# A change to a kernel

A Trainium2 kernel in raw Bass. Each change is traced through the code before it is run; then its result is given, and at the end why.

## The inputs

From the reference program:

~~~python
kernel_name = 'mk_prb_d1_jaxref_r4_b561d4'
_drawn_inputs = setup_inputs
def setup_inputs(seed: int=0):
    np.random.seed(seed)
    _w = jnp.asarray
    def _L0_attn_setup():
        import jax, jax.numpy as jnp
        import numpy as np
        D_MODEL = 512
        NUM_HEADS = 16
        DK = D_MODEL // NUM_HEADS
        key = jax.random.key(seed)
        kx, kq, kk, kv, ko = jax.random.split(key, 5)
        s = 1.0 / np.sqrt(D_MODEL)
        return {'x': jax.random.normal(kx, (4, 512, D_MODEL), dtype=jnp.float32), 'Wq': jax.random.normal(kq, (D_MODEL, D_MODEL), dtype=jnp.float32) * s, 'Wk': jax.random.normal(kk, (D_MODEL, D_MODEL), dtype=jnp.float32) * s, 'Wv': jax.random.normal(kv, (D_MODEL, D_MODEL), dtype=jnp.float32) * s, 'Wo': jax.random.normal(ko, (D_MODEL, D_MODEL), dtype=jnp.float32) * s}
    _L0_attn_in = _L0_attn_setup()
    def _L0_ffn_setup():
        import jax, jax.numpy as jnp
        import numpy as np
        B, S, H, I = (1, 64, 512, 1536)
        def _quantized_matmul(x, w, scale):
            wq = w.astype(jnp.float8_e4m3fn).astype(x.dtype)
            y = jnp.einsum('bsi,io->bso', x, wq)
            return y * scale
        key = jax.random.key(seed)
        ks = jax.random.split(key, 7)
        return {'x': jax.random.normal(ks[0], (B, S, H), dtype=jnp.float32), 'gate_w': jax.random.normal(ks[1], (H, I), dtype=jnp.float32) * 0.02, 'up_w': jax.random.normal(ks[2], (H, I), dtype=jnp.float32) * 0.02, 'down_w': jax.random.normal(ks[3], (I, H), dtype=jnp.float32) * 0.02, 'gate_scale': jax.random.uniform(ks[4], (I,), dtype=jnp.float32, minval=0.5, maxval=1.5), 'up_scale': jax.random.uniform(ks[5], (I,), dtype=jnp.float32, minval=0.5, maxval=1.5), 'down_scale': jax.random.uniform(ks[6], (H,), dtype=jnp.float32, minval=0.5, maxval=1.5)}
    _L0_ffn_in = _L0_ffn_setup()
    _d = {'L0_attn_x': _L0_attn_in['x'], 'L0_attn_Wq': _L0_attn_in['Wq'], 'L0_attn_Wk': _L0_attn_in['Wk'], 'L0_attn_Wv': _L0_attn_in['Wv'], 'L0_attn_Wo': _L0_attn_in['Wo'], 'L0_ffn_gate_w': _L0_ffn_in['gate_w'], 'L0_ffn_up_w': _L0_ffn_in['up_w'], 'L0_ffn_down_w': _L0_ffn_in['down_w'], 'L0_ffn_gate_scale': _L0_ffn_in['gate_scale'], 'L0_ffn_up_scale': _L0_ffn_in['up_scale'], 'L0_ffn_down_scale': _L0_ffn_in['down_scale']}
    _x0 = _d['L0_attn_x']
    _d['L0_attn_x'] = jax.random.normal(jax.random.fold_in(jax.random.key(seed), 1), (4, 1024, 512), dtype=_x0.dtype)
    del _x0
    return _d
def setup_inputs(seed=0):
    import zlib
    import numpy as np
    out = dict(_drawn_inputs(seed))
    spreads = {}
    factors = {}
    for name, (base, spread) in spreads.items():
        noise = np.random.default_rng([zlib.crc32(name.encode()), seed]).standard_normal(out[name].shape)
        drawn = base * np.exp(spread * noise) if base else spread * noise
        out[name] = jnp.asarray(drawn.astype(out[name].dtype))
    for name, factor in factors.items():
        out[name] = (out[name] * factor).astype(out[name].dtype)
    return out
~~~

## The kernel

This version passes the check below. Parts that the changes do not touch are left out, as marked.

~~~python
from contextlib import ExitStack
import concourse.bass as bass
from concourse import mybir
F32 = mybir.dt.float32
F16 = mybir.dt.float16
BF16 = mybir.dt.bfloat16
I32 = mybir.dt.int32
U32 = mybir.dt.uint32
ALU = mybir.AluOpType
ACT = mybir.ActivationFunctionType
AX = mybir.AxisListType
ds = bass.ds
P = 128
B, S, D = 4, 1024, 512
H, DK = 16, 32
INNER = 1536
KC = D // P
FC = INNER // P
NH = B * H
# ... lines 20 to 22 left out
QB = S // P
VE = 2 * DK + 2
VN = 2 * DK + 1
HI, LO = 0, 1
TERMS = ((HI, HI), (HI, LO), (LO, HI))
# ... lines 28 to 34 left out
HEADS_PER_IT = 4
NIT = NH // HEADS_PER_IT
LAG = S // (2 * P)
FT = 2 * P
# ... lines 39 to 55 left out
ROWS = (6, 7)
# ... lines 57 to 59 left out
NM, NE = len(M_UNITS), len(E_UNITS)
UNIT_WIDTH = [sum(w for _, _, w in pieces) for pieces in E_UNITS]
# ... lines 62 to 74 left out
POOL_LOW = (1, 2, 4)
DVE_LOW = tuple(u for u in range(NE) if u not in POOL_LOW)
RING = 5
# ... lines 78 to 90 left out
PV_STEP = {1: (0, 1), 2: (2,), 3: (3,), 5: (7,), 6: (6,), 7: (5,), 8: (4,)}
FIRST_ROW, LAST_ROW = (0, 7), (3, 4)
ROW_STEP = {6: 0, 15: 1, 24: 2, 32: 3}
DOWN_STEP = {0: [(0, 0), (0, 1)], 1: [(0, 2)], 2: [(0, 3)], 3: [(0, 4)], 4: [(0, 5)],
             9: [(1, 0), (1, 1)], 10: [(1, 2)], 11: [(1, 3)], 12: [(1, 4)], 13: [(1, 5)]}
DOWN_PIECES = 6
ADD_DOWN_STEP = {5: 0, 14: 1}
GATE_STEP = {4: 0, 6: 1, 8: 2, 14: 3, 16: 4, 18: 5, 22: 6, 23: 7, 25: 8, 27: 9, 31: 10, 33: 11}
UP_STEP = {5: 0, 7: 1, 13: 2, 15: 3, 17: 4, 18: 5, 22: 6, 24: 7, 26: 8, 27: 9, 31: 10, 34: 11}
TANH_STEP = {k + 1: f for k, f in UP_STEP.items()}
SWIGLU_STEP = {k + 2: f for k, f in UP_STEP.items()}
FUSE_STEP = {**{k + 3: f // 2 for k, f in UP_STEP.items() if f > 1 and f % 2 == 1}, 15: 0}
# ... lines 103 to 108 stand in the diff
    if k + STEPS in table and it > 0:
        found.append((table[k + STEPS], it - 1))
    return found
def of_head(table, n, u):
    found = [(table[u], n)] if u in table else []
    if u + U in table and n > 0:
        found.append((table[u + U], n - 1))
    return found
def wait(eng, sem, value):
    if value > 0:
        eng.wait_ge(sem, value)
class Rows:
    pass
def load_head(sp, rows, n, i):
    for dst, dram, parts in ((rows.q_st[i], rows.q_dram, (HI, LO, HI)), (rows.k_st[i], rows.k_dram, (HI, HI, LO))):
        for r, w in enumerate(parts):
            sp.dma_start(dst[r * DK:(r + 1) * DK, :], dram[w, ds(n, 1)].rearrange("a d t -> (a d) t")
# ... lines 126 to 132 left out
def maxima_scores(nc, pe, rows, banks, m, i, units):
    part = slice(0, 3 * DK)
    for u in units:
        blk, k0, w = M_UNITS[u]
        wait(pe, rows.m_red, NM * m + u + 1 - len(banks))
        nc.tensor.matmul(banks[u % len(banks)][:, 0:w], rows.q_st[i][part, blk * P:(blk + 1) * P],
                         rows.k_st[i][part, k0:k0 + w], start=True, stop=True).then_inc(rows.m_mm, 1)
def row_maxima(nc, dve, rows, banks, m, par, units):
    mx = rows.mx[par]
    for u in units:
# ... lines 143 to 148 left out
        src = banks[u % len(banks)][:, 0:w]
        at = mx[:, i:i + 1]
        if k0 + w == (i + 1) * P:
# ... lines 152 to 154 left out
            ins = nc.vector.tensor_tensor_reduce(
                out=rows.junk[u % 2][:, 0:w], in0=src, in1=rows.mask[:, 512 - w:512], scale=1.0,
                scalar=at if k0 else MASKED, op0=ALU.add, op1=ALU.max, accum_out=at)
        else:
            dve.wait_ge(rows.m_mm, NM * m + u + 1)
            ins = nc.vector.tensor_reduce(at, src, AX.X, ALU.max)
# ... lines 161 to 172 left out
def turn_maxima(nc, pe, rows, misc, ident, m):
    pe.wait_ge(rows.m_lo, m + 1)
    nc.tensor.transpose(misc[0:2 * MB, 0:P // 2].bitcast(F16), rows.m_part[:, :], ident[:, :]).then_inc(rows.mt_mm, 1)
def copy_row(nc, dve, rows, misc, m, i, last_use):
    dve.wait_ge(rows.mt_mm, m + 1)
    wait(dve, rows.row_loaded[(i + 2) % 4], 16 * last_use)
    nc.vector.tensor_copy(rows.m_row[i % 2][:, :], misc[0:2 * MB, 0:P // 2].bitcast(F16)).then_inc(rows.mt_copied, 1)
def prepare(nc, x, weights, ffn, scales, xn_dram, keep, rows, bank):
    wo_t, wg8, wu8, wd8, ident, s_exp, s_neg, c_out, half_gs, c_ff, ds_row = (
        keep[n] for n in ("wo_t", "wg8", "wu8", "wd8", "ident", "s_exp", "s_neg", "c_out", "half_gs", "c_ff", "ds_row"))
# ... lines 183 to 186 left out
    DCOL = D // NT
# ... lines 188 to 190 left out
    with ExitStack() as ctx:
        def sb(name, shape, dt):
            return ctx.enter_context(nc.sbuf_tensor(name, shape, dt))
        def sem(name):
            return ctx.enter_context(nc.semaphore(name))
        w_raw = [keep["shared"][:, :].rearrange("p (k d) -> p k d", k=KC)]
        w_raw += [sb(f"w_raw{m}", [P, KC, D], F32) for m in (1, 2)]
        w_part = [sb(f"w_part{i}", [P, 2, KC, D], F16) for i in range(2)]
        w_t = [sb(f"w_t{m}", [P, 2, KC, D], F16) for m in range(3)] + [wo_t]
        w_max = sb("w_max", [P, 4], F32)
        room = keep["res"][:, :, :].rearrange("p a d -> p (a d)")
        v_st = room[:, 0:H * NB * VE // 2].bitcast(F16).rearrange("p (h k e) -> p h k e", h=H, k=NB)
# ... lines 203 to 208 left out
        x_in = sb("x_in", [P, NB, D], F32)
        xn = sb("xn", [P, NB, D], F32)
        x_part = sb("x_part", [P, 2, KC, NB, P], F16)
        x_t = [sb(f"x_t{i}", [P, 2, KC, TILE], F16) for i in range(2)]
# ... lines 213 to 218 left out
        qk_st = [sb(f"qk_st{i}", [P, 2, TILE], F16) for i in range(8)]
# ... lines 220 to 274 left out
        early_banks = (bank[0], bank[1], bank[6], bank[7])
        @block.sync
        def _(sp):
# ... lines 278 to 292 left out
            def tile(t, par):
# ... lines 294 to 303 left out
                for c in range(8):
                    if (t, c) in HEADS_LOADED:
                        n = HEADS_LOADED[t, c]
                        for i in (0, KC):
# ... lines 308 to 314 left out
                    if (t, c) == (NT - 1, 5):
# ... lines 316 to 318 left out
                        sp.dma_start(keep["shared"][:, 0:KC * FT].bitcast(F16).rearrange("p (k t) -> p k t", t=FT),
                                     xn_dram[0:1].rearrange("a p w k t -> p (a w k) t")).then_inc(keep["xt_loaded"], 16)
                    dst = (q_dram if c < 4 else k_dram).rearrange(
                        "w (b c a) d (u t) -> b u c (a d) w t", b=B, c=KC, u=2)
                    sp.wait_ge(lo_done, 12 * t + c + 1)
                    sp.dma_start(dst[ds(t // 2, 1), ds(t % 2, 1), c % 4].rearrange("b u p w t -> p (b u w) t"),
# ... lines 325 to 340 left out
        def _(pool):
            nc.gpsimd.memset(ones[:, :], 1.0).then_inc(ones_ready, 1)
            nc.gpsimd.memset(ident[:, :], 0.0).then_inc(ident_zero, 1)
            pool.wait_ge(ident_zero, 1)
            nc.gpsimd.affine_select(out=ident[:, :], in_=ident[:, :], compare_op=ALU.not_equal, fill=1.0, base=0,
# ... lines 346 to 367 left out
            def x_low(t):
                pool.wait_ge(xhi_done, t + 1)
                pool.wait_ge(xt_mm, 4)
                wait(pool, x_turned[LO], 16 * (t - 1))
                for i in range(NB):
                    last = nc.gpsimd.tensor_tensor(x_part[:, LO, :, i, :], xn[:, i, :].rearrange("p (k f) -> p k f", f=P),
                                                   x_part[:, HI, :, i, :], ALU.subtract)
# ... lines 375 to 380 left out
        def wmax_bank(m):
            return bank[(2, 0, 5, 0)[m]][:, 0:P]
        def pair_of_pieces(n):
            return bank[(0, 1, 6, 7)[n]][:, :].bitcast(F16).rearrange("p (k o) -> p k o", k=2)
        @block.scalar
        def _(act):
            def x_high(t):
                act.wait_ge(xn_done, t + 1)
                wait(act, xt_mm, 4 * min(t, 1))
                wait(act, x_turned[HI], 16 * (t - 1))
                wait(act, xlo_done, t)
                nc.scalar.copy(x_part[:, HI, :, :, :].rearrange("p k i f -> p i k f"),
                               xn[:, :, :].rearrange("p i (k f) -> p i k f", f=P)).then_inc(xhi_done, 1)
            def copy_weights(m):
                for n in (0, 2):
                    act.wait_ge(wt_mm, 4 * m + n + 1)
                    nc.scalar.copy(w_t[m][:, n // 2, 0:2, :], pair_of_pieces(n)).then_inc(wt_act, 1)
            def weights_high(m):
                act.wait_ge(winv_done, m + 1)
                wait(act, wt_mm, 4 * (m - 1))
                nc.scalar.activation(w_part[m % 2][:, HI, :, :], w_raw[m % 3][:, :, :], ACT.Copy,
                                     scale=w_inv[:, m:m + 1]).then_inc(w_hi_done, 1)
            def copy_first_x():
                for n in (0, 2):
                    act.wait_ge(xt_mm, n + 1)
                    nc.scalar.copy(x_t[0][:, n // 2, 0:2, :], pair_of_pieces(n)).then_inc(xt_act, 1)
# ... lines 407 to 415 left out
            def load_scales():
# ... lines 417 to 420 left out
                act.dma_start(ds_row[:, :], down_s.rearrange("(a d) -> a d", a=1).broadcast_to([P, D])).then_inc(
# ... lines 422 to 433 left out
            def tile(t, par):
                for c in range(12):
# ... lines 436 to 440 left out
                    if c < 8:
                        wait(act, qk_stored[c], 16 * t)
                        nc.scalar.copy(qk_st[c][:, HI, :], bank[2 + c % 4][:, :]).then_inc(hi_done, 1)
                    else:
                        wait(act, v_stored, 16 * t)
                        nc.scalar.copy(v_st[:, :, c - 8, DK:2 * DK],
                                       bank[2 + c % 4][:, :].rearrange("p (h d) -> p h d", d=DK)).then_inc(hi_done, 1)
# ... lines 448 to 459 left out
        def _(dve):
# ... lines 461 to 488 left out
            def weights_max(m):
# ... lines 490 to 502 left out
                nc.vector.tensor_scalar(spread[:, m, :], ident[:, :], w_pow[:, at], None,
# ... lines 504 to 511 left out
            def weights_low(m):
                dve.wait_ge(w_hi_done, m + 1)
                nc.vector.scalar_tensor_tensor(w_part[m % 2][:, LO, :, :].rearrange("p c k -> p (c k)"),
                                               w_raw[m % 3][:, :, :].rearrange("p c k -> p (c k)"), w_inv[:, m:m + 1],
                                               w_part[m % 2][:, HI, :, :].rearrange("p c k -> p (c k)"),
# ... lines 517 to 523 left out
            def first_x_low():
                dve.wait_ge(xhi_done, 1)
                nc.vector.tensor_tensor(x_part[:, LO, :, :, :].rearrange("p k i f -> p i k f"),
                                        xn[:, :, :].rearrange("p i (k f) -> p i k f", f=P),
                                        x_part[:, HI, :, :, :].rearrange("p k i f -> p i k f"),
# ... lines 529 to 543 left out
            def magnitude(p):
                i, t = FF_PARTS[p]
                part = raw_part(i)
                dve.wait_ge(ffw_loaded[i], 16 * (t + 1))
                if i < 2:
                    nc.vector.tensor_reduce(ff_max[:, i, ds(t, 1)], part, AX.X, ALU.max,
                                            apply_absolute_value=True)
                wait(dve, rounded, p)
                nc.vector.tensor_scalar(cmag[:, :].bitcast(U32), part.bitcast(U32), EXP_BITS, None,
# ... lines 553 to 561 left out
            def take_step_off(p):
                i, t = FF_PARTS[p]
                dve.wait_ge(round_link, 3 * p + 3)
                mag, part = cmag[:, :], raw_part(i)
                if i < 2:
                    dst = (wg8, wu8)[i][:, :, :].rearrange("p k (h f) -> p (k h) f", h=2)[:, t, :]
                else:
                    dst = wd8[:, :, t * DCOL:(t + 1) * DCOL]
                    mag, part = mag.rearrange("p (c o) -> p c o", c=FC), part.rearrange("p (c o) -> p c o", c=FC)
                nc.vector.scalar_tensor_tensor(dst, mag, -1.5 * 2.0 ** -99, part, ALU.mult, ALU.add
                                               ).then_inc(rounded, 1)
            def feed_forward_maxima():
# ... lines 574 to 581 left out
                for i in range(4):
                    last = nc.vector.tensor_scalar(spread[:, i, :], ident[:, :], ff4g[:, i:i + 1], None, ALU.mult)
                last.then_inc(ffspread, 1)
            def feed_forward_factors():
                dve.wait_ge(ffmax_mm, 1)
                step(nc.vector.tensor_reduce(ff4g[:, :], bank[0][:, :].rearrange("p (n q) -> p n q", q=P), AX.X,
                                             ALU.max), 7)
                step(nc.vector.tensor_scalar(bound[:, 0:2], ff4g[:, 0:2], 2.0 ** -9, 1.125 * D, ALU.add, ALU.mult), 8)
# ... lines 590 to 623 left out
            def tile(t, par):
                plan = plan_of(t)
                for c in range(12):
# ... lines 627 to 632 left out
                    src = bank[2 + c % 4][:, :]
                    if c < 8:
                        nc.vector.tensor_tensor(qk_st[c][:, LO, :], src, qk_st[c][:, HI, :],
                                                ALU.subtract).then_inc(lo_done, 1)
                    else:
                        at = v_st[:, :, c - 8, :]
                        nc.vector.tensor_tensor(at[:, :, 0:DK], src.rearrange("p (h d) -> p h d", d=DK),
# ... lines 640 to 664 left out
                    if t >= NT - 2:
# ... lines 666 to 669 left out
                        if head == 1 and c == 1:
                            copy_row(nc, dve, rows, bank[7], 0, 0, 0)
            over_tiles(tile)
        @block.tensor
        def _(pe):
            def fill(n, block, signal):
                dst = pair_of_pieces(n)
                for k in range(2):
                    for i in range(4):
                        kc = 2 * (n % 2) + k
                        mm = nc.tensor.transpose(dst[:, k, i * P:(i + 1) * P],
                                                 block(n // 2, i, kc), ident[:, :])
                mm.then_inc(signal, 1)
            def turn_weights(m):
                for n in range(4):
# ... lines 685 to 689 left out
                    fill(n, lambda w, i, kc: w_part[m % 2][:, w, i, kc * P:(kc + 1) * P], wt_mm)
            def turn_first_x():
                for n in range(4):
                    pe.wait_ge(xhi_done if n < 2 else xlo_done, 1)
                    pe.wait_ge(wt_act if n % 2 == 0 else wt_dve, 1 + n // 2)
                    fill(n, lambda w, i, kc: x_part[:, w, kc, i, :], xt_mm)
# ... lines 696 to 698 left out
            def spread_ff_maxima():
                pe.wait_ge(rows.m_red, NM + (NM - 1) // len(early_banks) * len(early_banks) + 1)
                pe.wait_ge(ffspread, 1)
                nc.tensor.matmul(bank[0][:, :], ones[:, :], spread[:, :, :].rearrange("p n q -> p (n q)"), start=True,
# ... lines 703 to 708 left out
            def tile(t, par):
                for c in range(12):
# ... lines 711 to 724 left out
                    for wp, xp in TERMS:
                        for kc in range(KC):
                            if c < 8:
                                o = c % 4
                                lhs, rhs = w_t[c // 4][:, wp, kc, o * P:(o + 1) * P], x_t[par][:, xp, kc, :]
                            else:
                                i = c - 8
                                lhs, rhs = x_t[par][:, xp, kc, i * P:(i + 1) * P], w_t[2][:, wp, kc, :]
                            mm = nc.tensor.matmul(bank[2 + c % 4][:, :], lhs, rhs, start=first,
                                                  stop=((wp, xp) == TERMS[-1] and kc == KC - 1))
                            first = False
                    mm.then_inc(proj_mm, 1)
# ... lines 737 to 740 left out
                    if t >= NT - 2:
# ... lines 742 to 746 left out
                        if head == 1 and c == 0:
                            turn_maxima(nc, pe, rows, bank[7], ident, 0)
# ... lines 749 to 752 left out
def attend(nc, x, out, xn_dram, keep, rows, pair, bank):
    wo_t, wg8, wu8, wd8, ident, s_exp, s_neg, c_out, half_gs, c_ff, ds_row = (
        keep[n] for n in ("wo_t", "wg8", "wu8", "wd8", "ident", "s_exp", "s_neg", "c_out", "half_gs", "c_ff", "ds_row"))
    x_v = x.rearrange("b (i p) d -> (b i) p d", p=P)
    out_v = out.rearrange("b (i p) d -> (b i) p d", p=P)
    with ExitStack() as ctx:
        def sb(name, shape, dt):
            return ctx.enter_context(nc.sbuf_tensor(name, shape, dt))
        def sem(name):
            return ctx.enter_context(nc.semaphore(name))
        rows.q_st.append(sb("q_st3", [3 * DK + 2, S], F16))
        rows.k_st.append(sb("k_st3", [3 * DK + 2, S], F16))
        for i in (2, 3):
            rows.v_sb.append(sb(f"v_sb{i}", [P, QB, VE], F16))
        q_st, k_st, v_sb = rows.q_st, rows.k_st, rows.v_sb
        p32 = [sb(f"p32_{i}", [P, 512], F32) for i in range(RING)]
        probs = [sb(f"probs{i}", [P, 2, sum(UNIT_WIDTH)], F16) for i in range(2)]
        row32 = [sb(f"row32_{i}", [P, (ROWS[i] + 1) * P], F32) for i in range(2)]
        row16 = [sb(f"row16_{i}", [P, 2 * (ROWS[i] + 1) * P], F16) for i in range(2)]
        p_t = sb("p_t", [P, PT_SIZE], F16)
# ... lines 773 to 778 left out
        attn = sb("attn", [P, 2, QB, D], F32)
        a_part = sb("a_part", [P, 2, D], F16)
        a_t = sb("a_t", [P, 2, KC, P], F16)
        xt = keep["shared"][:, 0:KC * FT].bitcast(F16).rearrange("p (w k t) -> p w k t", w=2, k=KC)
# ... lines 783 to 785 left out
        fuse = sb("fuse", [P, 2, FC, FT], F16)
        ff_out = sb("ff_out", [P, D], F32)
        res = keep["res"]
        o_sb = [keep["shared"][:, KC * FT + i * D:KC * FT + (i + 1) * D] for i in range(2)]
        st_bank, m_bank = bank[0:2], bank[2:4]
        o_bank, ff_bank, misc = bank[4], bank[5:7], bank[7]
# ... lines 792 to 802 left out
        p_lo_dve = sem("p_lo_dve")
        p_lo_pool = sem("p_lo_pool")
# ... lines 805 to 808 left out
        row_exp = sem("row_exp")
# ... lines 810 to 812 left out
        row_turned = [sem(f"row_turned{i}") for i in range(2)]
        pv_mm = sem("pv_mm")
        o_link = sem("o_link")
        o_done = sem("o_done")
        ff_mm = sem("ff_mm")
        tanh_done = sem("tanh_done")
        ga_done = sem("ga_done")
        fu_done = sem("fu_done")
        fuse_hi = sem("fuse_hi")
        fuse_lo = sem("fuse_lo")
        down_mm = sem("down_mm")
        dn_link = sem("dn_link")
# ... lines 825 to 833 stand in the diff
        def fuse_pair(part, p):
            return fuse[:, part, 2 * p:2 * p + 2, :].rearrange("p f t -> p (f t)")
        def over_iterations(step):
            for it in range(NIT):
                step(it, it >= LAG)
        def take_low(eng, ops, units, u, n, signal):
            if u not in units:
                return
            e, at = NE * n + u, slice(u * 512, u * 512 + UNIT_WIDTH[u])
            eng.wait_ge(p_hi, e + 1)
            ops.tensor_tensor(probs[n % 2][:, LO, at], p32[e % RING][:, 0:UNIT_WIDTH[u]], probs[n % 2][:, HI, at],
# ... lines 845 to 856 stand in the diff
        def _(sp):
            def load_tile(t):
                sp.dma_start(xt[:, :, :, :].rearrange("p w k t -> p (w k) t"),
                             xn_dram[ds(t, 1)].rearrange("a p w k t -> p (a w k) t")).then_inc(xt_loaded, 16)
            for i in range(2):
                sp.sem_inc(out_stored[i], 16)
            def turn_row(n, r):
                sp.wait_ge(row_lo, 2 * n + r + 1)
                wait(sp, row_used, 2 * n - r)
                w = 2 * row_width(r)
                sp.dma_start_transpose(p_t[:, PT_AT[r]:PT_AT[r] + w].rearrange("p (b t) -> p b t", t=P),
                                       row16[r][:, :]).then_inc(row_turned[r], 16)
            def iteration(it, with_out):
                for s in range(HEADS_PER_IT):
                    n = 4 * it + s
                    if n + 3 < NH:
                        wait(sp, e_mm, NE * n)
                        load_head(sp, rows, n + 3, (s + 3) % 4)
                    if n + 2 < NH:
                        wait(sp, pv_mm, 2 * (n - 1))
                        load_v(sp, rows, n + 2, (s + 2) % 4)
                    if with_out and s in (1, 2):
                        turn_attention(s - 1, it - LAG)
                    if with_out and s in (2, 3):
                        store_out(2 * (it - LAG) + s - 2, s - 2, it - LAG)
# ... lines 882 to 885 left out
                    if n + 1 < NH:
                        store_row(sp, rows, (s + 1) % 4, n + 2)
                    for r in range(2):
                        turn_row(n, r)
                    if s == 3 and it < NIT - 1:
                        sp.wait_ge(ff_mm, FC * (it + 1))
                        load_tile(it + 1)
            def turn_attention(i, r):
                sp.wait_ge(split_done, 2 * r + i + 1)
                wait(sp, op_mm, 2 * r + i)
                sp.dma_start_transpose(a_t[:, :, :, :].rearrange("p w k t -> p (w k) t"),
                                       a_part[:, :, :].rearrange("p w d -> p (w d)")).then_inc(turned, 16)
            def store_out(b, i, r):
# ... lines 899 to 907 stand in the diff
            for i in range(4):
                sp.wait_ge(q_loaded[i], 96 * NIT)
                sp.wait_ge(v_loaded[i], 16 * NIT)
                sp.wait_ge(row_loaded[i], 16 * NIT)
            sp.wait_ge(xt_loaded, 16 * NIT)
            sp.wait_ge(turned, 16 * 2 * (NIT - LAG))
        @block.gpsimd
        def _(pool):
            pool.sem_inc(res_done, 1)
            nc.gpsimd.memset(k_st[3][3 * DK:3 * DK + 2, :], MSCALE).then_inc(ones_set, 1)
            pool.wait_ge(ones_set, 1)
            nc.gpsimd.tensor_copy(mask_bf[:, :], rows.mask[:, 512 - P:512]).then_inc(bf_set, 1)
            nc.gpsimd.tensor_copy(ident_bf[:, :], ident[:, :]).then_inc(bf_set, 1)
            def add_down(i, t):
                at = res[:, ds(t % 4 * 2 + i, 1), :].rearrange("p a d -> p (a d)")
                pool.wait_ge(dn_link, 2 * t + i + 1)
                pool.wait_ge(xb_loaded, 16 * (t + 1))
                nc.gpsimd.tensor_tensor(at, ff_out[:, :], at, ALU.add).then_inc(res_done, 1)
            def low_of_attention(i, r, part, rows):
                pool.wait_ge(split_link, 2 * r + i + 1)
                nc.gpsimd.tensor_tensor(part[:, LO, :], rows, part[:, HI, :], ALU.subtract).then_inc(split_done, 1)
            def low_of_fuse(p, t):
                pool.wait_ge(fuse_hi, FP * t + p + 1)
                nc.gpsimd.tensor_tensor(fuse_pair(LO, p), fu[p % FU][:, :], fuse_pair(HI, p),
                                        ALU.subtract).then_inc(fuse_lo, 1)
            def select(u, n):
# ... lines 934 to 938 left out
                at = p32[(NE * n + u) % RING][:, :].rearrange("p (b q) -> p b q", q=P)
# ... lines 940 to 947 left out
            def iteration(it, with_out):
                for s in range(HEADS_PER_IT):
                    n = 4 * it + s
                    for u in range(U):
# ... lines 952 to 954 left out
                        for unit, head in of_head(LOW_STEP, n, u):
                            take_low(pool, nc.gpsimd, POOL_LOW, unit, head, p_lo_pool)
                        if u in ROW_LOW_STEP:
                            low_of_row(ROW_LOW_STEP[u], n)
                        if u == 2 and n + 1 < NH:
                            low_maxima(nc, pool, rows, n + 1, (s + 1) % 2)
                        for p, ti in at_step(FUSE_STEP, it, k):
                            low_of_fuse(p, ti)
                        if k in ADD_DOWN_STEP and it > 0:
                            add_down(ADD_DOWN_STEP[k], it - 1)
                        if with_out and k - 1 in SPLIT_STEP:
                            i, r = SPLIT_STEP[k - 1], it - LAG
                            low_of_attention(i, r, a_part, attention_rows(i, r))
            over_iterations(iteration)
            take_low(pool, nc.gpsimd, POOL_LOW, 4, NH - 1, p_lo_pool)
# ... lines 970 to 980 stand in the diff
                e, w = NE * n + u, UNIT_WIDTH[u]
                act.wait_ge(exp_done, e + 1)
                if u in DIAGONAL:
                    act.wait_ge(diag_done, ND * n + sorted(DIAGONAL).index(u) + 1)
                if u == 0:
                    wait(act, pv_mm, 2 * (n - 1))
                nc.scalar.copy(probs[n % 2][:, HI, u * 512:u * 512 + w], p32[e % RING][:, 0:w]).then_inc(p_hi, 1)
            def exponentials(u, n):
                e, w = NE * n + u, UNIT_WIDTH[u]
                act.wait_ge(e_mm, e + 1)
                old = e - RING
                wait(act, p_lo_pool, low_parts(POOL_LOW, old))
                wait(act, p_lo_dve, low_parts(DVE_LOW, old))
                nc.scalar.activation(p32[e % RING][:, 0:w], st_bank[u % 2][:, 0:w],
                                     ACT.Exp, scale=s_exp[:, :]).then_inc(exp_done, 1)
            def exponentials_of_row(r, n):
                act.wait_ge(row_bias_set, 2 * n + r + 1)
                wait(act, row_lo, 2 * (n - 1) + r + 1)
                nc.scalar.activation(row32[r][:, :], row_bank[r][:, 0:row_width(r)], ACT.Exp,
                                     bias=row_bias[:, r:r + 1], scale=s_exp[:, :]).then_inc(row_exp, 1)
            def high_of_row(r, n):
                act.wait_ge(row_exp, 2 * n + r + 1)
                wait(act, row_turned[r], 16 * n)
                nc.scalar.copy(row16[r][:, 0:row_width(r)], row32[r][:, :]).then_inc(row_hi, 1)
# ... lines 1005 to 1010 left out
            def high_of_fuse(p, t):
# ... lines 1012 to 1014 left out
                nc.scalar.copy(fuse_pair(HI, p), fu[p % FU][:, :]).then_inc(fuse_hi, 1)
            def iteration(it, with_out):
                for s in range(HEADS_PER_IT):
                    n = HEADS_PER_IT * it + s
                    for u in range(U):
# ... lines 1020 to 1028 left out
                        if u == 1 and n + 1 < NH:
                            high_maxima(nc, act, rows, n + 1, (s + 1) % 2)
                        for f, t in at_step(TANH_STEP, it, k):
                            tanh_of_gate(f, t)
                        for p, t in at_step(FUSE_STEP, it, k):
                            high_of_fuse(p, t)
                        if with_out and k in SPLIT_STEP:
                            i, r = SPLIT_STEP[k], it - LAG
                            act.wait_ge(o_done, 2 * HEADS_PER_IT * it)
                            wait(act, turned, 16 * (2 * r + i))
                            nc.scalar.copy(a_part[:, HI, :], attention_rows(i, r)).then_inc(split_link, 1)
            over_iterations(iteration)
            take_high(NE - 1, NH - 1)
            for k in range(STEPS, STEPS + 3):
                for f, t in at_step(TANH_STEP, NIT - 1, k):
# ... lines 1044 to 1054 stand in the diff
                batch, head = n // H, n % H
                dve.wait_ge(pv_mm, 2 * n + half + 1)
                nc.vector.reciprocal(rsum[:, :], o_half[:, :, 2 * DK])
                nc.vector.tensor_reduce(o_sum[:, :, :], o_half[:, :, 0:2 * DK].rearrange("p i (w d) -> p i d w", w=2),
                                        AX.X, ALU.add).then_inc(o_link, 1)
                dve.wait_ge(o_link, 2 * n + half + 1)
                blocks = slice(half * QB // 2, (half + 1) * QB // 2)
                dst = attn[:, ds(batch % 2, 1), blocks, ds(head * DK, DK)].rearrange("p a i d -> p (a i) d")
# ... lines 1063 to 1073 stand in the diff
                blk = (r % 4) * 2 + i
                nc.vector.scalar_tensor_tensor(
                    o_sb[i][:, :], src[:, :], c_out[:, 0:1],
                    res[:, ds(blk, 1), :].rearrange("p a d -> p (a d)"), ALU.mult, ALU.add).then_inc(o_ready, 1)
            def scale_down(i, t):
                dve.wait_ge(down_mm, 2 * t + i + 1)
                dve.wait_ge(res_done, 2 * t + i + 1)
                nc.vector.tensor_tensor(ff_out[:, :], misc[:, :], ds_row[:, :], ALU.mult).then_inc(dn_link, 1)
            def swiglu(f, t):
                g = FC * t + f
                dve.wait_ge(tanh_done, g + 1)
                wait(dve, fu_done, g)
# ... lines 1086 to 1100 left out
            def iteration(it, with_out):
                for s in range(HEADS_PER_IT):
                    n = 4 * it + s
                    for u in range(U):
# ... lines 1105 to 1111 left out
                        if n + 2 < NH:
                            row_maxima(nc, dve, rows, m_bank, n + 2, s % 2, M_STEP.get(u, ()))
                        for unit, head in of_head(LOW_STEP, n, u):
                            take_low(dve, nc.vector, DVE_LOW, unit, head, p_lo_dve)
                        if k in ROW_STEP and n + 1 < NH:
                            copy_row(nc, dve, rows, misc, n + 1, (s + 1) % 4, it if s == 0 else it + 1)
                        if u == U - 1 and n > 0:
                            normalise(n - 1, 1)
                        if with_out and k in ADD_OUT_STEP:
                            add_output(ADD_OUT_STEP[k], it - LAG)
                        if k in ADD_DOWN_STEP and it > 0:
                            scale_down(ADD_DOWN_STEP[k], it - 1)
            over_iterations(iteration)
            take_low(dve, nc.vector, DVE_LOW, NE - 1, NH - 1, p_lo_dve)
            for k in range(STEPS, STEPS + 3):
                for f, t in at_step(SWIGLU_STEP, NIT - 1, k):
                    swiglu(f, t)
            for half in range(2):
# ... lines 1130 to 1145 stand in the diff
                e = NE * n + u
                wait(pe, exp_done, e - 1)
                if u == 3:
                    pe.wait_ge(row_exp, 2 * n + 2)
                at = 0
                for j, q0, w in E_UNITS[u]:
                    mm = nc.tensor.matmul(st_bank[u % 2][:, at:at + w], k_st[s][:, j * P:(j + 1) * P],
                                          q_st[s][:, q0:q0 + w], start=True, stop=True)
                    at += w
                mm.then_inc(e_mm, 1)
            def scores_of_row(n, s, r):
                if r == 0:
                    pe.wait_ge(rows.m_red, NM * min(n + 2, NH))
                else:
                    pe.wait_ge(exp_done, NE * n + 3)
                part, i, w = slice(0, 3 * DK), ROWS[r], row_width(r)
                for at, size in ((0, 512), (512, w - 512)):
                    nc.tensor.matmul(row_bank[r][:, at:at + size], q_st[s][part, i * P:(i + 1) * P],
                                     k_st[s][part, at:at + size], start=True, stop=at == 0)
# ... lines 1165 to 1168 left out
            def probabilities(n, i, j, part):
                if i in ROWS:
                    at = PT_AT[ROWS.index(i)] + part * (i + 1) * P + j * P
                    return p_t[:, at:at + P]
                at = p_column(j, i)
                return probs[n % 2][:, part, at:at + P]
            def values(n, s, i):
                if i in FIRST_ROW:
                    wait(pe, o_done, 2 * n + i // (QB // 2))
                if i in ROWS:
                    pe.wait_ge(row_turned[ROWS.index(i)], 16 * (n + 1))
                for j in range(i + 1):
                    for part in (HI, LO):
                        mm = nc.tensor.matmul(o_half[:, i % (QB // 2), :], probabilities(n, i, j, part),
                                              v_sb[s][:, j, 0:VN], start=(j == 0 and part == HI),
                                              stop=(j == i and part == LO))
                if i in ROWS:
                    mm.then_inc(row_used, 1)
                if i in LAST_ROW:
                    mm.then_inc(pv_mm, 1)
            def start_values(n, s, uses, units):
                if units < NE:
                    pe.wait_ge(v_loaded[s], 16 * uses)
                pe.wait_ge(p_lo_dve, len(DVE_LOW) * n + low_parts(DVE_LOW, units - 1))
                pe.wait_ge(p_lo_pool, len(POOL_LOW) * n + low_parts(POOL_LOW, units - 1))
            def feed_forward(h, f, it):
# ... lines 1195 to 1198 left out
                for part in (HI, LO):
                    for kc in range(KC):
                        mm = nc.tensor.matmul(ff_bank[f % 2][:, h * FT:(h + 1) * FT],
                                              (wg8, wu8)[h][:, kc, f * P:(f + 1) * P], xt[:, part, kc, :],
                                              start=(part == HI and kc == 0), stop=(part == LO and kc == KC - 1))
                if h == 1:
                    mm.then_inc(ff_mm, 1)
            def down(i, piece, t):
                units = range(piece * FC // DOWN_PIECES, (piece + 1) * FC // DOWN_PIECES)
                if i == 0:
                    pe.wait_ge(fuse_lo, FP * t + units[-1] // 2 + 1)
                for f in units:
                    for part in (HI, LO):
                        mm = nc.tensor.matmul(misc[:, :], fuse[:, part, f, i * P:(i + 1) * P], wd8[:, f, :],
# ... lines 1213 to 1226 stand in the diff
                    mm = nc.tensor.matmul(out[:, :], src[:, ap, kc, :], wo_t[:, wp, kc, :],
                                          start=(m == 0), stop=(m == len(products) - 1))
                if piece == PROJ_PIECES - 1:
                    mm.then_inc(op_mm, 1)
            def iteration(it, with_out):
                first = it == 0
                r = it - LAG
                for s in range(HEADS_PER_IT):
                    n = 4 * it + s
                    for u in range(U):
                        k = s * U + u
                        if u == 0:
# ... lines 1239 to 1245 left out
                        if n + 2 < NH:
                            units = M_STEP.get(u, ())
                            if 0 in units:
                                pe.wait_ge(q_loaded[(s + 2) % 4], 96 * ((it + 1) if s < 2 else (it + 2)))
                                pe.wait_ge(row_exp, 2 * n + 1)
# ... lines 1251 to 1256 left out
                        if k in ROW_STEP and n + 1 < NH:
# ... lines 1258 to 1263 left out
                            turn_maxima(nc, pe, rows, misc, ident, n + 1)
                        if not first:
                            for i, piece in DOWN_STEP.get(k, ()):
                                if piece == 0:
                                    pe.wait_ge(mt_copied, 4 * it + 1 + i)
                                down(i, piece, it - 1)
                        if k in GATE_STEP:
                            feed_forward(0, GATE_STEP[k], it)
                        if k in UP_STEP:
                            feed_forward(1, UP_STEP[k], it)
                        if with_out:
                            for i, piece in PROJ_STEP.get(k, ()):
                                if piece == 0:
                                    pe.wait_ge(mt_copied, 4 * it + 3 + i)
                                    pe.wait_ge(turned, 16 * (2 * r + i + 1))
# ... lines 1279 to 1314 stand in the diff
    v_dram = nc.dram_tensor("v_parts", (NH, P, QB, VE), F16, kind="Internal").ap()
    xn_dram = nc.dram_tensor("xn_parts", (NIT, P, 2, KC, FT), F16, kind="Internal").ap()
    with ExitStack() as ctx:
        def sb(name, shape, dt):
            return ctx.enter_context(nc.sbuf_tensor(name, shape, dt))
        def sem(name):
            return ctx.enter_context(nc.semaphore(name))
        pair = [ctx.enter_context(nc.psum_tensor(f"pair{i}", [P, 2 * 512], F32)) for i in range(2)]
        bank = [pair[i // 2][:, i % 2 * 512:(i % 2 + 1) * 512] for i in range(4)]
        bank += [ctx.enter_context(nc.psum_tensor(f"bank{i}", [P, 512], F32)) for i in range(4, 8)]
        keep = {"wo_t": sb("wo_t", [P, 2, KC, D], F16), "wg8": sb("wg8", [P, KC, INNER], F16),
                "wu8": sb("wu8", [P, KC, INNER], F16), "wd8": sb("wd8", [P, FC, D], F16),
                "ident": sb("ident", [P, P], F16), "s_exp": sb("s_exp", [P, 1], F32),
                "s_neg": sb("s_neg", [P, 1], F32),
                "c_out": sb("c_out", [P, 1], F32), "half_gs": sb("half_gs", [P, FC], F32),
                "c_ff": sb("c_ff", [P, FC], F32), "ds_row": sb("ds_row", [P, D], F32),
                "res": sb("res", [P, QB, D], F32), "v_stored": sem("v_stored"),
                "shared": sb("shared", [P, KC * D], F32), "xt_loaded": sem("xt_loaded")}
        rows = Rows()
        rows.q_dram, rows.k_dram, rows.v_dram = q_dram, k_dram, v_dram
        rows.q_st = [sb(f"q_st{i}", [3 * DK + 2, S], F16) for i in range(3)]
        rows.k_st = [sb(f"k_st{i}", [3 * DK + 2, S], F16) for i in range(3)]
        rows.v_sb = [sb(f"v_sb{i}", [P, QB, VE], F16) for i in range(2)]
# ... lines 1338 to 1341 left out
        rows.m_part = sb("m_part", [P, 2 * MB], F16)
        rows.m_row = [sb(f"m_row{i}", [2 * MB, P], F16) for i in range(2)]
# ... lines 1344 to 1353 left out
        prepare(nc, x, (wq, wk, wv, wo), (gate_w, up_w, down_w), (gate_s, up_s, down_s), xn_dram, keep, rows, bank)
        attend(nc, x, out, xn_dram, keep, rows, pair, bank)
_INS = ["L0_attn_x", "L0_attn_Wq", "L0_attn_Wk", "L0_attn_Wv", "L0_attn_Wo", "L0_ffn_gate_w", "L0_ffn_up_w",
        "L0_ffn_down_w", "L0_ffn_gate_scale", "L0_ffn_up_scale", "L0_ffn_down_scale"]
def kernel(**inputs):
# ... lines 1359 to 1368 left out
    args.append(nc.dram_tensor("out_0", (B, S, D), F32, kind="ExternalOutput").ap())
# ... lines 1370 to 1372 left out
~~~

## The check

Each version is built for the chip and then run in the instruction-level simulator with its race detector on. The run must end, and the outputs must be finite and agree with the reference within bounds. A version can fail by a data race, a semaphore race, a deadlock, NaN or inf, wrong values, a read of memory that it has not written, or a refusal by the build. The simulator fills memory that was never written with NaN and refuses most reads of bytes that still belong to an earlier tile. The race detector takes semaphore waits and drains, with what follows from them, as order. Queue order serves between TensorE's matmuls and transposes, except in the row-tile case below; on another engine it does not order a compute instruction's write after an earlier compute instruction's read, whatever the distance. It also counts as data races, when nothing orders them, two engines on one PSUM bank and 32-partition quadrant, reads included; two matmuls from different row tiles of one tiling mode into one bank and quadrant; and two Pool instructions in which different Q7 cores both read or both write the same 16 partitions, the cores being counted from each operand's start partition. A wait on an engine's compute instruction covers its earlier compute instructions. Most reads of SBUF or PSUM bytes last written under another tensor's name are refused, padding included.

## Change 1, to the kernel above

~~~diff
--- before.py
+++ after.py
@@ -103,6 +103,7 @@
 SPLIT_STEP = {12: 0, 20: 1}
 PROJ_STEP = {19: [(0, 0)], 20: [(0, 1)], 21: [(0, 2)], 28: [(1, 0)], 29: [(1, 1)], 30: [(1, 2)]}
 PROJ_PIECES = 3
+NLATE = 4
 ADD_OUT_STEP = {22: 0, 31: 1}
 def at_step(table, it, k):
     found = [(table[k], it)] if k in table else []
@@ -825,9 +826,8 @@
         res_done = sem("res_done")
         split_link = sem("split_link")
         split_done = sem("split_done")
-        turn_mm = sem("turn_mm")
         turned = sem("turned")
-        late_turned = sem("late_turned")
+        late_turned = [sem(f"late_turned{b}") for b in range(NLATE)]
         op_mm = sem("op_mm")
         o_ready = sem("o_ready")
         block = ctx.enter_context(nc.Block())
@@ -845,12 +845,11 @@
                               ALU.subtract).then_inc(signal, 1)
         def row_width(r):
             return (ROWS[r] + 1) * P
-        late_part = [probs[0][:, HI, i * 2 * D:(i + 1) * 2 * D].rearrange("p (w d) -> p w d", w=2)
-                     for i in range(2)]
-        late_t = [probs[0][:, LO, i * 2 * D:(i + 1) * 2 * D].rearrange("p (w k t) -> p w k t", w=2, k=KC)
-                  for i in range(2)]
-        def late(i, r):
-            return 2 * (r - (NIT - LAG)) + i
+        last_probs = probs[0][:, :, :].rearrange("p w e -> p (w e)")
+        late_part = [last_probs[:, b * 2 * D:(b + 1) * 2 * D].rearrange("p (w d) -> p w d", w=2) for b in range(NLATE)]
+        late_t = [p32[b][:, :].bitcast(F16).rearrange("p (w k t) -> p w k t", w=2, k=KC) for b in range(NLATE)]
+        def of_late(b):
+            return b % 2, NIT - LAG + b // 2
         def attention_rows(i, r):
             return attn[:, ds((r // 4) % 2, 1), ds((r % 4) * 2 + i, 1), :].rearrange("p a i d -> p (a i d)")
         @block.sync
@@ -899,9 +898,24 @@
                 sp.wait_ge(o_ready, 2 * r + i + 1)
                 sp.dma_start(out_v[ds(b, 1)].rearrange("a p d -> p (a d)"), o_sb[i][:, :]).then_inc(out_stored[i], 16)
             over_iterations(iteration)
-            for r in range(NIT - LAG, NIT):
-                for i in range(2):
-                    store_out(2 * r + i, i, r)
+            def turn_late(b):
+                i, r = of_late(b)
+                sp.wait_ge(split_done, 2 * r + i + 1)
+                if b >= NLATE:
+                    sp.wait_ge(op_mm, 2 * (NIT - LAG) + b - NLATE + 1)
+                sp.dma_start_transpose(late_t[b % NLATE].rearrange("p w k t -> p (w k) t"),
+                                       late_part[b % NLATE].rearrange("p w d -> p (w d)")).then_inc(late_turned[b % NLATE], 16)
+            sp.wait_ge(p_lo_pool, len(POOL_LOW) * NH)
+            sp.wait_ge(p_lo_dve, len(DVE_LOW) * NH)
+            for b in range(NLATE):
+                turn_late(b)
+            for b in range(2 * LAG):
+                if b + NLATE < 2 * LAG:
+                    turn_late(b + NLATE)
+                i, r = of_late(b)
+                store_out(2 * r + i, i, r)
+            for b in range(NLATE):
+                sp.wait_ge(late_turned[b], 16 * 2 * LAG // NLATE)
             for i in range(2):
                 sp.wait_ge(out_stored[i], 16 * (NIT + 1))
                 sp.wait_ge(row_turned[i], 16 * NH)
@@ -970,11 +984,11 @@
             for k in range(STEPS, STEPS + 3):
                 for p, t in at_step(FUSE_STEP, NIT - 1, k):
                     low_of_fuse(p, t)
-            for i in range(2):
-                add_down(i, NIT - 1)
-            for r in range(NIT - LAG, NIT):
-                for i in range(2):
-                    low_of_attention(i, r, late_part[i], attention_rows(i, r))
+            for b in range(2 * LAG):
+                i, r = of_late(b)
+                low_of_attention(i, r, late_part[b % NLATE], attention_rows(i, r))
+                if b in (3, 5):
+                    add_down((b - 3) // 2, NIT - 1)
         @block.scalar
         def _(act):
             def take_high(u, n):
@@ -1044,11 +1058,13 @@
                     tanh_of_gate(f, t)
                 for p, t in at_step(FUSE_STEP, NIT - 1, k):
                     high_of_fuse(p, t)
-            act.wait_ge(o_done, 2 * NH)
-            for r in range(NIT - LAG, NIT):
-                for i in range(2):
-                    wait(act, turn_mm, late(i, r) - 1)
-                    nc.scalar.copy(late_part[i][:, HI, :], attention_rows(i, r)).then_inc(split_link, 1)
+            for b in range(2 * LAG):
+                i, r = of_late(b)
+                if b in (0, LAG):
+                    act.wait_ge(o_done, 2 * NH - 1 + b // LAG)
+                if b >= NLATE:
+                    act.wait_ge(late_turned[b % NLATE], 16 * (b // NLATE))
+                nc.scalar.copy(late_part[b % NLATE][:, HI, :], attention_rows(i, r)).then_inc(split_link, 1)
         @block.vector
         def _(dve):
             def normalise(n, half):
@@ -1063,11 +1079,6 @@
                 nc.vector.tensor_tensor(dst, o_sum[:, :, :],
                                         rsum[:, :].unsqueeze(2).broadcast_to([P, QB // 2, DK]),
                                         ALU.mult).then_inc(o_done, 1)
-            def copy_turned(i, r):
-                dve.wait_ge(turn_mm, late(i, r) + 1)
-                dve.wait_ge(op_mm, 2 * r + i - 1)
-                nc.vector.tensor_copy(late_t[i].rearrange("p w k t -> p (w k t)"),
-                                      bank[i][:, :].bitcast(F16)).then_inc(late_turned, 1)
             def add_output(i, r, src=misc):
                 dve.wait_ge(op_mm, 2 * r + i + 1)
                 dve.wait_ge(out_stored[i], 16 * (r + 1))
@@ -1130,16 +1141,12 @@
                 normalise(NH - 1, half)
             for i in range(2):
                 scale_down(i, NIT - 1)
-            def last_iteration(r, more):
-                copy_turned(1, r)
-                add_output(0, r, bank[2])
-                if more:
-                    copy_turned(0, r + 1)
-                add_output(1, r, bank[3])
-            copy_turned(0, NIT - LAG)
-            dve.wait_ge(res_done, 2 * NIT + 1)
-            for r in range(NIT - LAG, NIT):
-                last_iteration(r, r < NIT - 1)
+            dve.wait_ge(res_done, 2 * (NIT - 1) + 1)
+            for b in range(2 * LAG):
+                i, r = of_late(b)
+                if b == 2 * LAG - 2:
+                    dve.wait_ge(res_done, 2 * NIT + 1)
+                add_output(i, r, bank[2 + i])
         @block.tensor
         def _(pe):
             def scores(n, s, u):
@@ -1213,14 +1220,6 @@
                                               start=(f == 0 and part == HI), stop=(f == FC - 1 and part == LO))
                 if piece == DOWN_PIECES - 1:
                     mm.then_inc(down_mm, 1)
-            def turn_attention(i, r, out, src):
-                pe.wait_ge(split_done, 2 * r + i + 1)
-                dst = out[:, :].bitcast(F16).rearrange("p (w k t) -> p w k t", w=2, k=KC)
-                for part in (HI, LO):
-                    for kc in range(KC):
-                        mm = nc.tensor.transpose(dst[:, part, kc, :], src[:, part, kc * P:(kc + 1) * P],
-                                                 ident[:, :])
-                mm.then_inc(turn_mm, 1)
             def project(i, piece, r, out=misc, src=a_t):
                 products = [(ap, wp, kc) for ap, wp in TERMS for kc in range(KC)]
                 for m, (ap, wp, kc) in list(enumerate(products))[piece * 4:piece * 4 + 4]:
@@ -1279,36 +1278,25 @@
                                 project(i, piece, r)
             over_iterations(iteration)
             start_values(NH - 1, 3, NIT, 3)
-            for i in range(3):
+            for i in range(4):
                 values(NH - 1, 3, i)
             pe.wait_ge(o_ready, 2 * (NIT - LAG))
             for piece in range(DOWN_PIECES - 1):
                 down(0, piece, NIT - 1)
             start_values(NH - 1, 3, NIT, NE)
-            for i in (3, 7, 6, 5, 4):
+            for i in (7, 6, 5, 4):
                 values(NH - 1, 3, i)
             down(0, DOWN_PIECES - 1, NIT - 1)
             pe.wait_ge(dn_link, 2 * NIT - 1)
             for piece in range(DOWN_PIECES):
                 down(1, piece, NIT - 1)
-            def last_turn(i, r):
-                wait(pe, late_turned, late(i, r) - 1)
-                turn_attention(i, r, bank[i], late_part[i])
-            def last_project(i, r):
+            pe.wait_ge(row_exp, 2 * NH)
+            for b in range(2 * LAG):
+                i, r = of_late(b)
                 pe.wait_ge(o_ready, 2 * r + i - 1)
-                pe.wait_ge(late_turned, late(i, r) + 1)
+                pe.wait_ge(late_turned[b % NLATE], 16 * (b // NLATE + 1))
                 for piece in range(PROJ_PIECES):
-                    project(i, piece, r, bank[2 + i], late_t[i])
-            def last_iteration(r, more):
-                last_turn(1, r)
-                last_project(0, r)
-                if more:
-                    last_turn(0, r + 1)
-                last_project(1, r)
-            pe.wait_ge(row_exp, 2 * NH)
-            last_turn(0, NIT - LAG)
-            for r in range(NIT - LAG, NIT):
-                last_iteration(r, r < NIT - 1)
+                    project(i, piece, r, bank[2 + i], late_t[b % NLATE])
 def build(nc, x, wq, wk, wv, wo, gate_w, up_w, down_w, gate_s, up_s, down_s, out):
     q_dram = nc.dram_tensor("q_parts", (2, NH, DK, S), F16, kind="Internal").ap()
     k_dram = nc.dram_tensor("k_parts", (2, NH, DK, S), F16, kind="Internal").ap()
~~~

### Trace

**1. Hunks in order.**
- a. Adds `NLATE = 4`.
- b. Removes `turn_mm`; `late_turned` becomes four semaphores.
- c. `late_part[b]` becomes four slices of the flattened `probs[0]`; `late_t[b]` becomes `p32[b]` bitcast to F16; `of_late(b)` replaces `late`.
- d. SP tail: new `turn_late` DMA transposes, waits on `p_lo_pool`, `p_lo_dve`, `split_done`, `op_mm`, `late_turned`; stores interleaved.
- e. Pool tail: `low_of_attention` over b = 0..7, `add_down` after b = 3 and 5.
- f. ACT tail: `o_done` wait split into two; `late_turned` wait replaces `turn_mm`.
- g. DVE `copy_turned` removed.
- h. DVE tail: `add_output` over b, with two `res_done` waits.
- i. PE `turn_attention` removed.
- j. PE tail: `values` row 3 moves ahead of `down(0)`; projection loop reads `late_t[b % 4]` into `bank[2 + i]`.

**2. Constants.** NH = 64, NIT = 16, LAG = 4, QB = 8, FC = 12. `of_late(b)` = (b % 2, 12 + b // 2), so 2r + i = 24 + b. Before the tail, `split_link`, `split_done`, `op_mm` and `o_ready` each total 24, `down_mm` and `dn_link` 30, `res_done` 1 + 30 = 31.

**3. Shapes.** `late_part[b]` spans F16 columns 1024b to 1024b + 1024, ending at 4096. The passing code sliced 2048 columns out of each of HI and LO, so `2 * sum(UNIT_WIDTH)` is at least 4096 and the slices fit. `p32[b]` is 512 F32 = 1024 F16 = 2·4·128, and RING = 5 covers b = 0..3. The transpose has a 2-byte dtype, 128 partitions, an SBUF destination and the SP queue, which meets the constraints in the Trainium skill's "DMA: Bandwidth & Descriptors". All transposes stay on the one SP stream. `late_t` is written whole by the DMA under the name `p32_b` before PE reads it. No space is added.

**4. Is `probs[0]` free for ACT at b = 0?** ACT waits `o_done >= 127`, which is `normalise(63, 0)`, behind `pv_mm >= 127`. That increment sits on row 3 of head 63. Head 62 (the last reader of `probs[0]`) precedes it in PE order. DVE's low writes for head 62 precede `normalise`, and Pool's are covered by `start_values` waits on PE. Head 63 uses `probs[1]`. Closed by the `o_done` wait.

**5. Are the `attn` rows ready?** r % 4 · 2 + i = b, batch (r // 4) % 2 = 1. Blocks 0..3 are half 0 (`o_done` 127), blocks 4..7 half 1. At b = 4, `2 * NH - 1 + b // LAG` = 128. Pool reads the same rows behind `split_link >= 25 + b`. Both halves are covered.

**6. The moved `values(63, 3, 3)`.** It now follows `start_values(NH - 1, 3, NIT, 3)`, which waits for low parts only through unit 2. Does row 3 read `probs` from unit 3 or later? `E_UNITS`, `p_column` and `low_parts` are left out. The printed geometry: columns needed are query blocks 0..5 (6 and 7 are `ROWS`), 21 blocks of 128, and `take_low(..., 4, NH - 1)` with `NE - 1` handled on DVE fits NE = 6. Rows 0..3 need 10 blocks, and three units hold up to 12. The layout itself cannot be confirmed from printed lines; the in-loop `PV_STEP` has row 3 at step 3 among the first half rows, consistent with rows 0..3 needing only early units. The printed lines show no fault.

**7. Is `p32[b]` free for the DMA write?** SP waits `p_lo_pool >= len(POOL_LOW) * 64` and `p_lo_dve >= len(DVE_LOW) * 64`, the full totals. Each `take_low` waits `p_hi >= e + 1`, which follows `exp_done` and `diag_done`. Every exp write, select, high read and low read of `p32` is therefore ordered before the first transpose.

**8. Slot reuse, b = 4..7.** ACT overwrites `late_part[b % 4]` HI after `late_turned[b % 4] >= 16`: the transpose of b − 4 has finished reading, and it followed `split_done`, so Pool's read of HI too. Pool's LO write follows `split_link >= 25 + b`, hence the same. SP overwrites `late_t` after `op_mm >= 24 + b - 4 + 1`, the projection of b − 4. PE waits 16·(b // 4 + 1): 16, then 32. The second DMA on a semaphore issues only after PE consumed the first, and after ACT's wait at 16 through `split_done`, so each wait is met by one DMA. Final wait: `16 * 2 * LAG // NLATE` = 128 // 4 = 32, matching two DMAs.

**9. Deadlock?** Pool order: low0..3, add_down(0), low4, low5, add_down(1), low6, low7. DVE order: normalise 0, 1, scale_down 0, scale_down 1, then the add_outputs.
- `scale_down(0, 15)` needs `down_mm` 31 and `res_done` 31, both reachable.
- `scale_down(1, 15)` needs `res_done` 32 = add_down(0), after low0..3, which need only ACT b = 0..3 and `o_done` 127.
- add_down(1) needs low4 and low5: ACT needs `o_done` 128 and `late_turned[0]`, `[1]` at 16, issued by SP in the first loop with no `op_mm` wait.
- `turn_late(4)` needs `op_mm` 25: project 0 needs `o_ready` 23 and `down(1)` done, which needs `dn_link` 31.
- `turn_late(4 + b)` needs project b, which needs `o_ready >= 23 + b` = add_output(b − 2), which needs `out_stored` of block b − 4 or earlier. At b = 3: project 3 needs add_output(1), `out_stored[1] >= 208`, met by the preset 16 plus 12 stores. add_output(2) needs store(0), issued right after `turn_late(4)`.
- ACT b = 6, 7 need `late_turned[2]`, `[3]`, from the first loop.
No cycle forms.

**10. `res` blocks.** `add_down(i, t)` writes block t % 4 · 2 + i. Blocks 0..5 come from t = 12..14, complete at `res_done` 31 = `2 * (NIT - 1) + 1`. Blocks 6 and 7 come from t = 15; at b = 6 DVE waits 33 = `2 * NIT + 1`. Does the delayed add_down collide with add_output of other blocks? They touch disjoint blocks. `ff_out` is guarded by `res_done >= 32` in `scale_down(1)`. The reload of `res` for t = 15 (`xb_loaded`) is in left-out SP lines, unchanged.

**11. PSUM and removed waits.** `copy_turned` took with it `turn_mm` and `op_mm >= 2r + i - 1`, guarding `late_t` and `bank[0:2]`; those banks are now unused in the tail and step 8 replaces the guard. `last_turn` took `split_done`, now on SP. `bank[2 + i]` is rewritten at b after `o_ready >= 23 + b`, the DVE read of b − 2. First use follows `row_exp >= 128`. The old path reached project 0 also through `o_done` 128; now `dn_link >= 31` follows both `normalise` calls on DVE, so earlier DVE reads of banks 2 and 3 remain covered. `normalise(63, 0)` may now run during `down(0)`: `o_bank` is bank 4, `misc` bank 7, and row 7 waits `o_done >= 127`.

**12. Pool neighbours.** All tail Pool operands start at partition 0 over 128 partitions, so each core keeps its own 16. low(b + 4) rewrites LO that low(b) wrote, ordered by the chain in step 8.

**13. Weighing.** No printed line yields a race, cycle or illegal operand. The riskiest new access is the DMA write into `p32[b]`, closed by the two full-count `p_lo` waits and `op_mm`. The open point is row 3's dependence on units beyond 2, which rests on left-out tables. The forecast is a pass.

Verdict before the run: it passes the check (chance of passing: 80 in 100).

### Result

The version passed the check.

## Why change 1 passed

A near version failed with a semaphore race:

~~~text
SemaphoreRace: Activation (I-10901) waits for semaphore $209 late_turned >= 16, which can be met by SP (I-4596) (incremented it to 16) and also by SP (I-4600) (incremented it to 48): on hardware the wait may pass after either.
~~~

From that version to this one:

~~~diff
--- before.py
+++ after.py
@@ -828,5 +828,5 @@
         split_done = sem("split_done")
         turned = sem("turned")
-        late_turned = sem("late_turned")
+        late_turned = [sem(f"late_turned{b}") for b in range(NLATE)]
         op_mm = sem("op_mm")
         o_ready = sem("o_ready")
@@ -905,5 +905,5 @@
                     sp.wait_ge(op_mm, 2 * (NIT - LAG) + b - NLATE + 1)
                 sp.dma_start_transpose(late_t[b % NLATE].rearrange("p w k t -> p (w k) t"),
-                                       late_part[b % NLATE].rearrange("p w d -> p (w d)")).then_inc(late_turned, 16)
+                                       late_part[b % NLATE].rearrange("p w d -> p (w d)")).then_inc(late_turned[b % NLATE], 16)
             sp.wait_ge(p_lo_pool, len(POOL_LOW) * NH)
             sp.wait_ge(p_lo_dve, len(DVE_LOW) * NH)
@@ -915,5 +915,6 @@
                 i, r = of_late(b)
                 store_out(2 * r + i, i, r)
-            sp.wait_ge(late_turned, 16 * 2 * LAG)
+            for b in range(NLATE):
+                sp.wait_ge(late_turned[b], 16 * 2 * LAG // NLATE)
             for i in range(2):
                 sp.wait_ge(out_stored[i], 16 * (NIT + 1))
@@ -1063,5 +1064,5 @@
                     act.wait_ge(o_done, 2 * NH - 1 + b // LAG)
                 if b >= NLATE:
-                    act.wait_ge(late_turned, 16 * (b - NLATE + 1))
+                    act.wait_ge(late_turned[b % NLATE], 16 * (b // NLATE))
                 nc.scalar.copy(late_part[b % NLATE][:, HI, :], attention_rows(i, r)).then_inc(split_link, 1)
         @block.vector
@@ -1294,5 +1295,5 @@
                 i, r = of_late(b)
                 pe.wait_ge(o_ready, 2 * r + i - 1)
-                pe.wait_ge(late_turned, 16 * (b + 1))
+                pe.wait_ge(late_turned[b % NLATE], 16 * (b // NLATE + 1))
                 for piece in range(PROJ_PIECES):
                     project(i, piece, r, bank[2 + i], late_t[b % NLATE])
~~~

The weakest place is the counting of the four `turn_late` transposes, which SP issues with no completion wait between them. The rule comes from the Trainium skill's "DMA: Bandwidth & Descriptors": HWDGE completion is not FIFO per issuing engine, and DMAs in flight that share a semaphore can fill each other's count. The message states the same rule.

In the near version, ACT's `act.wait_ge(late_turned, 16 * (b - NLATE + 1))` is 16 at b = 4. I-4596 and I-4600, likely `turn_late(0)` and `turn_late(2)`, can both meet it. ACT could then overwrite `late_part[0]` while transpose 0 still reads it (not run on a chip). PE's `16 * (b + 1)` had the same ambiguity, which the message does not report.

Here `.then_inc(late_turned[b % NLATE], 16)` gives each slot its own semaphore and two DMAs. The second waits `split_done >= 25 + b`, which follows ACT's wait at 16 through `split_link`. It also waits `op_mm >= 21 + b`, which follows PE's wait at 16. So 16 can only mean the first DMA and 32 means both.

The earlier passing kernel's single `late_turned` was safe because in-order DVE copies incremented it by 1. `turned` stays single because `wait(sp, op_mm, 2 * r + i)` keeps one such transpose in flight.

The trace in hindsight. Step 8 decided it: one semaphore per slot, with the second DMA ordered behind both waits at 16. Step 13 ranked the `p32[b]` write as riskiest, while the near run points at the semaphore counting.

Step 6 rested on the left-out `E_UNITS`, `p_column` and `low_parts`, and guessed NE = 6. The pass settles, for the checker only, that the moved row 3 is ordered after what it reads; NE itself stays unconfirmed. Step 10 rested on the left-out reload behind `xb_loaded`, and step 11 on `o_half` lying in `o_bank`, which is not printed.

To carry over. When a change replaces in-order engine copies with several DMAs in flight, check that each intermediate wait value can be met by one DMA only. One semaphore per slot does this, with the slot's next DMA issued behind every wait on the previous count or behind the completion of the slot's previous DMA.
